# A change to a kernel

A Trainium2 kernel in Tile. Each change is traced through the code before it is run; then its result is given, and at the end why.

## The inputs

From the reference program:

~~~python
kernel_name = 'mk_gnn_ffn_d2_gnn_r32_6ed72a'
~~~

The reference program's inputs, by name, type and shape:

~~~text
x: float32 [3125, 256]
src: int32 [50000]
dst: int32 [50000]
edge_attr_3: float32 [50000, 3]
edge_type_64: int32 [50000]
L0_gnn_query_emb: float32 [256]
L0_gnn_Wq: float32 [256, 256]
L0_gnn_bq: float32 [256]
L0_gnn_Wk: float32 [256, 256]
L0_gnn_bk: float32 [256]
L0_gnn_Wv: float32 [256, 256]
L0_gnn_bv: float32 [256]
L0_gnn_rel_w: float32 [64, 64]
L0_gnn_Wo: float32 [256, 256]
L0_gnn_bo: float32 [256]
L0_gnn_gamma: float32 [256]
L0_gnn_beta: float32 [256]
L0_ffn_attention_mask: float32 [8, 1, 1, 128]
L0_ffn_wr: float32 [256, 1]
L0_ffn_br: float32 [1]
L0_ffn_w1: float32 [256, 1024]
L0_ffn_b1: float32 [1024]
L0_ffn_w2: float32 [1024, 256]
L0_ffn_b2: float32 [256]
L1_gnn_lin_src_w0: float32 [64, 64]
L1_gnn_lin_src_w1: float32 [64, 64]
L1_gnn_lin_dst_w0: float32 [64, 64]
L1_gnn_lin_dst_w1: float32 [64, 64]
L1_gnn_tp1_w00: float32 [64, 64]
L1_gnn_tp1_w11: float32 [64, 64]
L1_gnn_tp1_w01: float32 [64, 64]
L1_gnn_tp1_w10: float32 [64, 64]
L1_gnn_tp2_w00: float32 [64, 64]
L1_gnn_tp2_w11: float32 [64, 64]
L1_gnn_tp2_w01: float32 [64, 64]
L1_gnn_tp2_w10: float32 [64, 64]
L1_gnn_lin_hidden_w0: float32 [64, 64]
L1_gnn_lin_hidden_w1: float32 [64, 64]
L1_gnn_lin_scalar_w: float32 [64, 64]
L1_ffn_Wr: float32 [256, 8]
L1_ffn_W1s: float32 [256, 1024]
L1_ffn_b1s: float32 [1024]
L1_ffn_W2s: float32 [1024, 256]
L1_ffn_b2s: float32 [256]
L1_ffn_W1p: float32 [8, 256, 1024]
L1_ffn_b1p: float32 [8, 1024]
L1_ffn_W2p: float32 [8, 1024, 256]
L1_ffn_b2p: float32 [8, 256]
~~~

## The kernel

This version passes the check below. Parts that the changes do not touch are left out, as marked.

~~~python
import math
from contextlib import ExitStack
import numpy as np
import concourse.bass as bass
import concourse.tile as tile
from concourse import mybir
F32 = mybir.dt.float32
F32R = mybir.dt.float32r
BF = mybir.dt.bfloat16
I32 = mybir.dt.int32
AF = mybir.ActivationFunctionType
OP = mybir.AluOpType
AX = mybir.AxisListType
PSUM = bass.MemoryType.PSUM
DRAM = bass.MemoryType.DRAM
N, D, E = 3125, 256, 50000
NT = (N + 127) // 128
NPAD = NT * 128
LAST = N - (NT - 1) * 128
NS = 392
NG = NS // 4
NB = 8
NBAT = (NG + NB - 1) // NB
BIG = 3.0e38
PADV = 1 << 20
EPS = 1e-5
NSL, NST = 32, 28
def dap(a, off, ap):
    return bass.AP(tensor=a.tensor, offset=a.offset + off, ap=ap)
class Kern:
    def __init__(self, tc, a, out):
        self.tc, self.nc, self.a, self.out = tc, tc.nc, a, out
    def pool(self, name, bufs=1, space=None, ctx=None, side=None):
# ... lines 34 to 39 stand in the diff
        c = self.cp = self.pool("consts")
        self.dp = self.pool("dram", space=DRAM)
        ji = c.tile([128, 128], I32, name="ji")
        nc.gpsimd.iota(ji, pattern=[[1, 128]], base=0, channel_multiplier=-1)
        self.idf = c.tile([128, 128], F32, name="idf")
        nc.vector.tensor_scalar(self.idf, ji, 0.0, None, op0=OP.is_equal)
        self.idb = c.tile([128, 128], BF, name="idb")
        nc.vector.tensor_copy(self.idb, self.idf)
        self.iof = c.tile([128, 128], F32, name="iof")
        nc.gpsimd.iota(self.iof, pattern=[[1, 128]], base=0, channel_multiplier=0,
                       allow_small_or_imprecise_dtypes=True)
        self.iop = c.tile([128, 1], F32, name="iop")
        nc.gpsimd.iota(self.iop, pattern=[[1, 1]], base=0, channel_multiplier=1,
                       allow_small_or_imprecise_dtypes=True)
# ... lines 54 to 59 left out
        self.ones = c.tile([128, 128], F32, name="ones")
        nc.vector.memset(self.ones, 1.0)
    def split(self, pool, src, shape, name, bufs=None, lo_engine=None):
        nc = self.nc
        kw = {} if bufs is None else {"bufs": bufs}
        hi = pool.tile(shape, F32R, name=name + "h", **kw)
        lo = pool.tile(shape, F32R, name=name + "l", **kw)
        nc.scalar.copy(hi, src)
        (lo_engine or nc.vector).tensor_tensor(lo, src, hi.bitcast(F32), op=OP.subtract)
        return hi, lo
    def mm3(self, out, lh, ll, rh, rl, start, stop):
        nc = self.nc
# ... lines 72 to 91 stand in the diff
                nc.scalar.activation(y[:, t, :], x[:, t, :], AF.Identity, bias=mb[:, i:i + 1], scale=rs[:, i:i + 1])
            else:
                nc.vector.tensor_scalar(y[:, t, :], x[:, t, :], rs[:, i:i + 1], mb[:, i:i + 1],
                                        op0=OP.mult, op1=OP.add)
    def meta(self):
        nc, a, dp = self.nc, self.a, self.dp
        cp = self.mp = self.pool("metac")
        src, dst, typ, att = a["src"], a["dst"], a["edge_type_64"], a["edge_attr_3"]
        self.srcT = cp.tile([128, NS], I32, name="srcT")
# ... lines 101 to 105 left out
        self.sh = cp.tile([128, NS, 3], F32, name="sh")
# ... lines 107 to 117 left out
            def rows(dest, ap, w, wid, base=0):
                for j in range(3):
                    lo = 1 if (base < 0 and j == 0) else 0
                    nc.sync.dma_start(dest[lo:128, j, 0:wid], dap(ap, w * (128 * (128 * j + lo) + base),
                                                                 [[128 * w, 128 - lo], [1, wid]]))
                if base < 0:
                    nc.sync.dma_start(dest[0:1, 0, w:wid], dap(ap, 0, [[wid, 1], [1, wid - w]]))
                nc.sync.dma_start(dest[0:6, 3, 0:wid], dap(ap, w * (128 * 384 + base), [[128 * w, 6], [1, wid]]))
                k = w * (E - 128 * 390 - base)
                nc.sync.dma_start(dest[6:7, 3, 0:k], dap(ap, w * (128 * 390 + base), [[k, 1], [1, k]]))
# ... lines 128 to 166 left out
            dg = p.tile([128, 4, 128], F32, name="dg")
# ... lines 168 to 176 left out
                    pt = ps.tile([128, 128], F32, name="pt", tag="ps")
# ... lines 178 to 210 left out
            po = ps.tile([128, NG], F32, name="po", tag="ps")
# ... lines 212 to 249 left out
        nc, a, cp, dp = self.nc, self.a, self.cp, self.dp
        self.qtab = dp.tile([NPAD + 128, 256], F32, name="qtab")
        self.kvtab = dp.tile([NPAD, 512], F32, name="kvtab")
        self.nfd = dp.tile([NPAD, 256], F32, name="nfd")
# ... lines 254 to 258 left out
            nf = p.tile([128, NT, 256], F32, name="nf0")
# ... lines 260 to 292 left out
                    pt = ps.tile([128, 2, 128], F32, name="pt")
# ... lines 294 to 302 left out
                    kv = w.tile([128, 512], F32, name="kv")
# ... lines 304 to 308 left out
    def gnn0(self):
        nc, a, tc = self.nc, self.a, self.tc
        self.agg0 = self.dp.tile([N + 128, 264], F32, name="agg0")
        PF = 3
        with ExitStack() as ctx:
# ... lines 314 to 335 left out
            DG, TY, QW, KV, OT, OY, QE, RE, SC, EX, US, CV, PN, OH = ({} for _ in range(14))
# ... lines 337 to 372 left out
                    SC[b] = w2.tile([128, 4, 32], F32, name="sc")
# ... lines 374 to 406 left out
            def msteps(b):
# ... lines 408 to 440 left out
                scan(ff, PN[b][:, 0], st, CV[b][:, 0:1], False)
                scan(fb, PN[b][:, 1], st, CV[b][:, 1:2], True)
                nc.vector.tensor_tensor(ff, ff, fb, op=OP.max)
                nc.vector.tensor_tensor(ff, st, ff, op=OP.subtract)
                nc.scalar.activation(fb, ff, AF.Exp)
                ex = mi[:, 128:256]
                nc.tensor.transpose(ex, fb, self.idf)
# ... lines 448 to 472 stand in the diff
                PA[g] = pa
            def evac(g):
                AB[g] = w2.tile([128, 260], F32, name="ab")
                nc.scalar.copy(AB[g], PA.pop(g))
            def comb(g):
                b, i = divmod(g, NB)
                pu = PU[g] = p1.tile([128, 260], F32, name="pu")
                nc.tensor.matmul(pu, lhsT=TG.pop(g), rhs=AB.pop(g), start=True, stop=True)
                if g and i:
                    nc.tensor.matmul(pu[0:1, :], lhsT=self.oc[:, g:g + 1], rhs=US[g - 1], start=False, stop=True,
                                     skip_group_check=True)
                elif g:
# ... lines 485 to 493 stand in the diff
                rv = nc.sync.value_load(self.bg[0:1, g:g + 1], min_val=0, max_val=N)
                nc.sync.dma_start(self.agg0[bass.ds(rv, 128), 0:260], US[g])
            AB, PA = {}, {}
# ... lines 497 to 499 left out
            def pump():
                if mq and next(mq[0], mq) is mq:
                    mq.pop(0)
# ... lines 503 to 539 left out
    def tile_rows(self, t):
        return LAST if t == NT - 1 else 128
    def ffn_weights(self, p, w1, w2, name, stage, bufs=None):
        nc = self.nc
        kw = {} if bufs is None else {"bufs": bufs}
        res = []
        for nm, src, shape, pat in (("1", w1, [128, 2, 1024], "(c p) f -> p c f"),
                                    ("2", w2, [128, 8, 256], "(c p) f -> p c f")):
            f = stage.tile(shape, F32, name=name + nm + "f", tag="stage")
            nc.sync.dma_start(f, src.rearrange(pat, p=128))
            hi = p.tile(shape, F32R, name=name + nm + "h", **kw)
            lo = p.tile(shape, F32R, name=name + nm + "l", **kw)
            nc.scalar.copy(hi, f)
            nc.vector.tensor_tensor(lo, f, hi.bitcast(F32), op=OP.subtract)
            if nm == "1":
                res.append([lambda c, s, t=t: t[:, c, s] for t in (hi, lo)])
            else:
                res.append([lambda f, t=t: t[:, f, :] for t in (hi, lo)])
        return res
    def xsplit(self, w, ps, tiles, name):
        nc = self.nc
        n = 128 * len(tiles)
        pt = ps.tile([128, 2, 256], F32, name="pt")
        for i, xt in enumerate(tiles):
            for c in range(2):
                nc.tensor.transpose(pt[:, c, 128 * i:128 * i + 128], xt[:, 128 * c:128 * c + 128], self.idf)
        hi = w.tile([128, 2, 256], F32R, name=name + "h")
        lo = w.tile([128, 2, 256], F32R, name=name + "l")
        nc.scalar.copy(hi[:, :, 0:n], pt[:, :, 0:n])
        nc.vector.tensor_tensor(lo[:, :, 0:n], pt[:, :, 0:n], hi[:, :, 0:n].bitcast(F32), op=OP.subtract)
        return hi, lo, n
    def ffn(self, w, ph, py, xh, xl, n, w1, w2, b1, act, emit, bias=None):
        nc = self.nc
        hs = []
        for f2 in range(4):
            p = ph.tile([128, 2, 256], F32, name="ph")
            for k in range(2):
                f = 2 * f2 + k
                for c in range(2):
                    s = slice(128 * f, 128 * f + 128)
                    self.mm3(p[:, k, 0:n], w1[0](c, s), w1[1](c, s), xh[:, c, 0:n], xl[:, c, 0:n],
                             c == 0, c == 1)
            h = w.tile([128, 2, 256], F32, name="h")
# ... lines 583 to 590 stand in the diff
        y = py.tile([128, 2, 256], F32, name="py")
        for i in range(n // 128):
            if bias is not None:
                nc.tensor.matmul(y[:, i, :], lhsT=bias[0][i], rhs=bias[1], start=True, stop=False)
            for f in range(8):
                s = slice(128 * i, 128 * i + 128)
                hh, hl = hs[f // 2]
                self.mm3(y[:, i, :], hh[:, f % 2, s], hl[:, f % 2, s], w2[0](f), w2[1](f),
                         f == 0 and bias is None, f == 7)
            emit(i, y[:, i, :])
    def bcast(self, p, ap, n, name, eng=None):
# ... lines 602 to 743 stand in the diff
        self.ru = gp.tile([128, 128], F32, name="ru")
# ... lines 745 to 826 stand in the diff
        PF = 3
        with ExitStack() as ctx:
            ftp = self.pool("g1ft", bufs=PF + 4, ctx=ctx)
            w2 = self.pool("g1w2", bufs=2, ctx=ctx)
            w3 = self.pool("g1w3", bufs=3, ctx=ctx)
            pp = self.pool("g1pp", bufs=1, space=PSUM, ctx=ctx)
            FT, XT, HT, EO, G3, OR, OC_, AB, TG, US, PA, PU = ({} for _ in range(12))
# ... lines 834 to 839 left out
            def dots(g):
                sh = self.sh[:, 4 * g:4 * g + 4, :, None].to_broadcast([128, 4, 3, 64])
# ... lines 842 to 863 left out
                nm = w3.tile([128, 4], F32, name="nm")
# ... lines 865 to 895 left out
                pa = PA[g] = pp.tile([128, 256], F32, name="pa")
# ... lines 897 to 915 left out
                pu = PU[g] = pp.tile([128, 256], F32, name="pu")
# ... lines 917 to 978 left out
            pt = ps.tile([128, 2, 256], F32, name="pt")
# ... lines 980 to 988 left out
                    f = stg.tile([128, 1024], F32, name="stg")
# ... lines 990 to 1006 left out
                    ag = w.tile([128, 256], F32, name="ag", bufs=3)
# ... lines 1008 to 1014 left out
                    pl = ps.tile([128, 2, 256], F32, name="py")
# ... lines 1016 to 1025 left out
            cd = p.tile([128, 8, NT], F32, name="cd")
# ... lines 1027 to 1056 left out
            tri = p.tile([128, 128], F32, name="tri")
            nc.vector.tensor_scalar(tri, self.iof, self.iop, None, op0=OP.is_gt)
            fl = lambda x: x.rearrange("p e t -> p (e t)")
            pr = ps.tile([128, 2, 256], F32, name="pt")
# ... lines 1061 to 1110 left out
                pm = ps.tile([128, 2, 256], F32, name="pt")
# ... lines 1112 to 1127 left out
                def emit(i, y):
                    nc.vector.tensor_copy(yt[:, i, :], y)
                    if i:
                        nc.scalar.dma_start(self.ybuf[256 * s:256 * s + 256].rearrange("(i p) d -> p i d", p=128), yt)
# ... lines 1132 to 1164 left out
        nv = nc.values_load(self.badi, min_val=0, max_val=1 << 20)
# ... lines 1166 to 1217 left out
    def general0(self):
        nc, a = self.nc, self.a
        def body(p, ps, off, n, gather, across, eq, old):
# ... lines 1221 to 1230 left out
            sc = p.tile([128, 4], F32, name="gsc")
# ... lines 1232 to 1236 left out
            for h in range(4):
                nc.vector.tensor_tensor(t, msk, across(sc[:, h:h + 1]), op=OP.add)
                nc.vector.tensor_reduce(mx[:, h:h + 1], t, axis=AX.X, op=OP.max)
            new = p.tile([128, 264], F32, name="gnew")
            nc.vector.tensor_tensor(new[:, 260:264], mx, old[:, 260:264], op=OP.max)
            s1 = p.tile([128, 4], F32, name="gs1")
            nc.vector.tensor_tensor(s1, old[:, 260:264], new[:, 260:264], op=OP.subtract)
# ... lines 1244 to 1258 stand in the diff
    def general1(self):
        nc, a = self.nc, self.a
        def body(p, ps, off, n, gather, across, eq, old):
            ft = p.tile([128, 576], F32, name="gft")
            gather(ft[:, 0:512], self.ftab, 0)
# ... lines 1264 to 1315 left out
            pa = ps.tile([128, 256], F32, name="gpa1")
# ... lines 1317 to 1320 left out
    def body(self):
        ET = mybir.EngineType
        tc = self.tc
        with ExitStack() as outer:
            self.ctx = outer
            self.consts()
            with ExitStack() as ctx:
                self.ctx = ctx
                self.meta()
                self.qkv()
                with tc.manual_schedule(engines={ET.SP, ET.Pool}):
                    self.gnn0()
# ... lines 1333 to 1339 stand in the diff
                self.general1()
            self.ctx = outer
            self.moe()
NAMES = ["x", "src", "dst", "edge_attr_3", "edge_type_64"] + ["L0_gnn_" + k for k in (
    "query_emb", "Wq", "bq", "Wk", "bk", "Wv", "bv", "rel_w", "Wo", "bo", "gamma", "beta")] + [
    "L0_ffn_" + k for k in ("wr", "br", "w1", "b1", "w2", "b2")] + ["L1_gnn_" + k for k in (
    "lin_src_w0", "lin_src_w1", "tp1_w00", "tp1_w11", "tp1_w01", "tp1_w10", "tp2_w00", "tp2_w11", "tp2_w01",
    "tp2_w10", "lin_hidden_w0", "lin_hidden_w1", "lin_scalar_w")] + ["L1_ffn_" + k for k in (
# ... lines 1348 to 1362 left out
~~~

## The check

Each version is built for the chip and then run in the instruction-level simulator with its race detector on. The run must end, and the outputs must be finite and agree with the reference within bounds. A version can fail by a data race, a semaphore race, a deadlock, NaN or inf, wrong values, a read of memory that it has not written, or a refusal by the build. The simulator fills memory that was never written with NaN and refuses most reads of bytes that still belong to an earlier tile. Tile gives a tile its slot at its first write; tiles of one tag take their slots in the order in which the code first writes them, while other ready work may be reordered; a deadlock over slots is found when the kernel is built.

## Change 1, to the kernel above

~~~diff
--- before.py
+++ after.py
@@ -34,6 +34,8 @@
         kw = {} if space is None else {"space": space}
         if side is not None:
             kw["side"] = side
+        if space != DRAM:
+            kw["reuse_waits"] = "tile"
         return (ctx or self.ctx).enter_context(self.tc.tile_pool(name=name, bufs=bufs, **kw))
     def consts(self):
         nc = self.nc
@@ -72,20 +74,37 @@
         nc.tensor.matmul(out, lhsT=lh, rhs=rh, start=start, stop=False)
         nc.tensor.matmul(out, lhsT=lh, rhs=rl, start=False, stop=False)
         nc.tensor.matmul(out, lhsT=ll, rhs=rh, start=False, stop=stop)
+    def rsqrt(self, pool, v, n, nm):
+        nc = self.nc
+        i = pool.tile([128, n], I32, name=nm + "ri")
+        nc.vector.tensor_scalar(i, v.bitcast(I32), 1, None, op0=OP.arith_shift_right)
+        nc.vector.tensor_scalar(i, i, -1.0, float(0x5F3759DF), op0=OP.mult, op1=OP.add)
+        y = i.bitcast(F32)
+        t = pool.tile([128, n], F32, name=nm + "rt")
+        for _ in range(3):
+            nc.vector.scalar_tensor_tensor(t, y, -0.5, y, op0=OP.mult, op1=OP.mult)
+            nc.vector.tensor_tensor(t, t, v, op=OP.mult)
+            nc.vector.scalar_tensor_tensor(y, t, 1.5, y, op0=OP.add, op1=OP.mult)
+        return y
+    def stats(self, pool, tiles, nm):
+        nc = self.nc
+        n = len(tiles)
+        mv = pool.tile([128, n, 2], F32, name=nm + "mv")
+        for i, x in enumerate(tiles):
+            st = pool.tile([128, 6], F32, name=nm + "st", bufs=4)
+            nc.vector.bn_stats(st, x)
+            nc.vector.bn_aggr(mv[:, i, :], st)
+        v = pool.tile([128, n], F32, name=nm + "v")
+        nc.vector.tensor_scalar(v, mv[:, :, 1], EPS, None, op0=OP.add)
+        return mv[:, :, 0], self.rsqrt(pool, v, n, nm)
+    def shift(self, pool, mean, rs, nm):
+        mb = pool.tile([128, mean.shape[-1]], F32, name=nm + "mb")
+        self.nc.vector.scalar_tensor_tensor(mb, mean, -1.0, rs, op0=OP.mult, op1=OP.mult)
+        return mb
     def layernorm(self, pool, x, y, t0, t1, nm):
         nc = self.nc
-        n = t1 - t0
-        mv = pool.tile([128, n, 2], F32, name=nm + "mv")
-        for t in range(t0, t1):
-            st = pool.tile([128, 6], F32, name=nm + "st", bufs=4)
-            nc.vector.bn_stats(st, x[:, t, :])
-            nc.vector.bn_aggr(mv[:, t - t0, :], st)
-        rs = pool.tile([128, n], F32, name=nm + "rs")
-        nc.vector.tensor_scalar(rs, mv[:, :, 1], EPS, None, op0=OP.add)
-        nc.scalar.activation(rs, rs, AF.Sqrt)
-        nc.vector.reciprocal(rs, rs)
-        mb = pool.tile([128, n], F32, name=nm + "mb")
-        nc.vector.scalar_tensor_tensor(mb, mv[:, :, 0], -1.0, rs, op0=OP.mult, op1=OP.mult)
+        mean, rs = self.stats(pool, [x[:, t, :] for t in range(t0, t1)], nm)
+        mb = self.shift(pool, mean, rs, nm)
         for t in range(t0, t1):
             i = t - t0
             if t % 2:
@@ -448,25 +467,22 @@
                 yield
                 EX[b] = w3.tile([128, 4, 32], F32, name="ex")
                 nc.scalar.copy(fl(EX[b]), ex)
-            VE, TG, PU = {}, {}, {}
+            TG, PU = {}, {}
             def vex(g, half):
                 b, i = divmod(g, NB)
                 if half == 0:
-                    VE[g] = w2.tile([128, 4, 4, 65], F32, name="ve")
-                    nc.vector.tensor_copy(VE[g][:, :, :, 64],
+                    nc.vector.tensor_copy(KV[g][:, :, 252:256],
                                           EX[b][:, :, 4 * i:4 * i + 4].rearrange("p h s -> p s h"))
-                ve = VE[g]
                 for s in (2 * half, 2 * half + 1):
                     for h in range(4):
-                        nc.scalar.activation(ve[:, s, h, 0:64], KV[g][:, s, 256 + 64 * h:320 + 64 * h], AF.Copy,
-                                             scale=EX[b][:, h, 4 * i + s:4 * i + s + 1])
+                        v = KV[g][:, s, 256 + 64 * h:320 + 64 * h]
+                        nc.scalar.activation(v, v, AF.Copy, scale=EX[b][:, h, 4 * i + s:4 * i + s + 1])
             def aggr(g):
                 b, i = divmod(g, NB)
-                ve = VE.pop(g)
                 pa = p1.tile([128, 260], F32, name="pa")
                 for s in range(4):
                     nc.tensor.matmul(pa[32 * s:32 * s + 32, :], lhsT=OH[b][:, 4 * i + s, :],
-                                     rhs=ve[:, s].rearrange("p h d -> p (h d)"), start=True, stop=True,
+                                     rhs=KV[g][:, s, 252:512], start=True, stop=True,
                                      tile_position=(0, 32 * s))
                 TG[g] = w3.tile([128, 128], F32, name="tg")
                 nc.vector.tensor_scalar(TG[g], self.iof, self.valc[:, g:g + 1], None, op0=OP.is_equal)
@@ -485,9 +501,9 @@
                     of = w2.tile([128, 4], F32, name="of")
                     nc.vector.tensor_scalar(of, CV[b][:, 2:6], self.oc[:, g:g + 1], None, op0=OP.mult)
                     for h in range(4):
-                        nc.tensor.matmul(pu[0:1, 65 * h:65 * h + 65], lhsT=of[:, h:h + 1],
-                                         rhs=US[g - 1][:, 65 * h:65 * h + 65], start=False, stop=True,
-                                         skip_group_check=True)
+                        for sl in (slice(h, h + 1), slice(4 + 64 * h, 68 + 64 * h)):
+                            nc.tensor.matmul(pu[0:1, sl], lhsT=of[:, h:h + 1], rhs=US[g - 1][:, sl], start=False,
+                                             stop=True, skip_group_check=True)
             def fin(g):
                 US[g] = w3.tile([128, 260], F32, name="us")
                 nc.scalar.copy(US[g], PU.pop(g))
@@ -583,8 +599,8 @@
             for k in range(2):
                 f = 2 * f2 + k
                 nc.scalar.activation(h[:, k, 0:n], p[:, k, 0:n], act, bias=b1[:, f:f + 1])
-            hh = w.tile([128, 2, 256], F32R, name="hh", bufs=6)
-            hl = w.tile([128, 2, 256], F32R, name="hl", bufs=6)
+            hh = w.tile([128, 2, 256], F32R, name="hh", bufs=5)
+            hl = w.tile([128, 2, 256], F32R, name="hl", bufs=5)
             nc.scalar.copy(hh[:, :, 0:n], h[:, :, 0:n])
             nc.vector.tensor_tensor(hl[:, :, 0:n], h[:, :, 0:n], hh[:, :, 0:n].bitcast(F32), op=OP.subtract)
             hs.append((hh, hl))
@@ -602,142 +618,205 @@
         t = p.tile([128, n], F32, name=name)
         (eng or self.nc.sync).dma_start(t, dap(ap, 0, [[0, 128], [1, n]]))
         return t
-    def colload(self, p, ap, k, name):
+    def colload(self, p, ap, k, name, eng=None):
         t = p.tile([128, k], F32, name=name)
-        self.nc.sync.dma_start(t, dap(ap, 0, [[1, 128], [128, k]]))
+        (eng or self.nc.sync).dma_start(t, dap(ap, 0, [[1, 128], [128, k]]))
         return t
     def mid(self):
         nc, a, cp, dp = self.nc, self.a, self.cp, self.dp
         KK = 1561
         x2 = self.x2
+        self.ftab = dp.tile([NPAD, 512], F32, name="ftab")
         with ExitStack() as ctx:
             p = self.pool("mid", ctx=ctx)
+            ps = self.pool("midp", bufs=2, space=PSUM, ctx=ctx)
+            with ExitStack() as c2:
+                stg = self.pool("mids", ctx=c2)
+                wof = stg.tile([128, 2, 256], F32, name="wof")
+                nc.sync.dma_start(wof, a["L0_gnn_Wo"].rearrange("(c p) f -> p c f", p=128))
+                woh, wol = self.split(p, wof, [128, 2, 256], "wo")
+                w1, w2 = self.ffn_weights(p, a["L0_ffn_w1"], a["L0_ffn_w2"], "f0", stg)
+                wxh, wxl = self.g1weights(p, stg, ps)
             w = self.pool("midw", bufs=2, ctx=ctx)
-            stg = self.pool("mids", ctx=ctx)
-            ps = self.pool("midp", bufs=2, space=PSUM, ctx=ctx)
-            wof = stg.tile([128, 2, 256], F32, name="wof", tag="stage")
-            nc.sync.dma_start(wof, a["L0_gnn_Wo"].rearrange("(c p) f -> p c f", p=128))
-            woh, wol = self.split(p, wof, [128, 2, 256], "wo")
-            w1, w2 = self.ffn_weights(p, a["L0_ffn_w1"], a["L0_ffn_w2"], "f0", stg)
-            b1 = self.colload(p, a["L0_ffn_b1"], 8, "b1")
-            b2 = self.bcast(p, a["L0_ffn_b2"], 256, "b2")
-            bo = self.bcast(p, a["L0_gnn_bo"], 256, "bo")
-            gam = self.bcast(p, a["L0_gnn_gamma"], 256, "gam")
-            bet = self.bcast(p, a["L0_gnn_beta"], 256, "bet")
-            wr = self.bcast(p, a["L0_ffn_wr"], 256, "wr")
-            br = self.bcast(p, a["L0_ffn_br"], 1, "br")
+            q = nc.scalar
+            b1 = self.colload(p, a["L0_ffn_b1"], 8, "b1", q)
+            b2 = self.bcast(p, a["L0_ffn_b2"], 256, "b2", q)
+            bo = self.bcast(p, a["L0_gnn_bo"], 256, "bo", q)
+            gam = self.bcast(p, a["L0_gnn_gamma"], 256, "gam", q)
+            bet = self.bcast(p, a["L0_gnn_beta"], 256, "bet", q)
+            wr = self.bcast(p, a["L0_ffn_wr"], 256, "wr", q)
+            br = self.bcast(p, a["L0_ffn_br"], 1, "br", q)
             xu = p.tile([128, NT, 256], F32, name="xu")
-            r = x2
             wv = p.tile([128, NT], F32, name="wv")
             CH = 5
-            for t0 in range(0, NT, CH):
-                for t in range(t0, t0 + CH):
-                    rows = self.tile_rows(t)
-                    ag = w.tile([128, 4, 65], F32, name="ag", bufs=3)
-                    v = w.tile([128, 256], F32, name="v", bufs=3)
-                    nf = w.tile([128, 256], F32, name="nf", bufs=3)
-                    if rows < 128:
-                        nc.gpsimd.memset(ag, 0.0)
-                    nc.sync.dma_start(ag[:rows].rearrange("p h d -> p (h d)"), self.agg0[128 * t:128 * t + rows, 0:260])
-                    nc.sync.dma_start(v, self.kvtab[128 * t:128 * t + 128, 256:512])
-                    nc.sync.dma_start(nf, self.nfd[128 * t:128 * t + 128, :])
-                    no = w.tile([128, 4], F32, name="no", bufs=3)
-                    rd = w.tile([128, 4], F32, name="rd", bufs=3)
-                    nc.vector.tensor_scalar(no, ag[:, :, 64], 0.0, None, op0=OP.is_equal)
-                    nc.vector.tensor_tensor(rd, ag[:, :, 64], no, op=OP.add)
-                    nc.vector.reciprocal(rd, rd)
-                    m = w.tile([128, 256], F32, name="m", bufs=3)
-                    nc.vector.tensor_tensor(m.rearrange("p (h d) -> p h d", h=4), ag[:, :, 0:64],
-                                            rd[:, :, None].to_broadcast([128, 4, 64]), op=OP.mult)
-                    nc.vector.scalar_tensor_tensor(m, v, no[:, 0:1], m, op0=OP.mult, op1=OP.add)
-                    mh, ml, _ = self.xsplit(w, ps, [m], "m")
-                    po = ps.tile([128, 2, 256], F32, name="po")
-                    for c in range(2):
-                        self.mm3(po[:, 0, :], mh[:, c, 0:128], ml[:, c, 0:128], woh[:, c, :], wol[:, c, :],
-                                 c == 0, c == 1)
-                    nc.gpsimd.tensor_tensor(nf, nf, bo, op=OP.add)
-                    nc.vector.tensor_tensor(r[:, t, :], po[:, 0, :], nf, op=OP.add)
-                self.layernorm(w, r, r, t0, t0 + CH, "lnr")
-                for t in range(t0, t0 + CH):
-                    rows = self.tile_rows(t)
-                    x = w.tile([128, 256], F32, name="xin", bufs=3)
-                    if rows < 128:
-                        nc.gpsimd.memset(x, 0.0)
-                    nc.sync.dma_start(x[:rows], a["x"][128 * t:128 * t + rows, :])
-                    nc.gpsimd.tensor_tensor(x, x, bet, op=OP.add)
-                    nc.vector.tensor_tensor(r[:, t, :], r[:, t, :], gam, op=OP.mult)
-                    nc.vector.tensor_tensor(r[:, t, :], r[:, t, :], x, op=OP.add)
-                self.layernorm(w, r, xu, t0, t0 + CH, "lnu")
-                for t in range(t0, t0 + CH):
+            def front(t0):
+                ld = {}
+                for n_ in ("ag", "v", "nf", "x"):
+                    ld[n_] = w.tile([128, CH, 260 if n_ == "ag" else 256], F32, name=n_,
+                                    bufs=1 if n_ in ("v", "nf") else 2)
+                rows = lambda ap: ap.rearrange("(t p) d -> p t d", p=128)
+                full = CH if t0 + CH < NT else CH - 1
+                r0, r1 = 128 * t0, 128 * (t0 + full)
+                for n_, ap in (("ag", self.agg0[:, 0:260]), ("x", a["x"])):
+                    if full < CH:
+                        nc.gpsimd.memset(ld[n_][:, full, :], 0.0)
+                        nc.sync.dma_start(ld[n_][:LAST, full, :], ap[r1:N])
+                    nc.sync.dma_start(ld[n_][:, 0:full, :], rows(ap[r0:r1]))
+                nc.sync.dma_start(ld["v"], rows(self.kvtab[r0:r0 + 128 * CH, 256:512]))
+                nc.sync.dma_start(ld["nf"], rows(self.nfd[r0:r0 + 128 * CH, :]))
+                den, m = ld["ag"][:, :, 0:4], ld["ag"][:, :, 4:260]
+                no = w.tile([128, CH, 4], F32, name="no")
+                rd = w.tile([128, CH, 4], F32, name="rd")
+                nc.vector.tensor_scalar(no, den, 0.0, None, op0=OP.is_equal)
+                nc.vector.tensor_tensor(rd, den, no, op=OP.add)
+                nc.vector.reciprocal(rd, rd)
+                for i in range(CH):
+                    nc.scalar.activation(ld["v"][:, i, :], ld["v"][:, i, :], AF.Copy, scale=no[:, i, 0:1])
+                m4 = m.rearrange("p t (h d) -> p t h d", h=4)
+                nc.vector.tensor_tensor(m4, m4, rd[:, :, :, None].to_broadcast([128, CH, 4, 64]), op=OP.mult)
+                nc.gpsimd.tensor_tensor(m, m, ld["v"], op=OP.add)
+                nc.gpsimd.tensor_tensor(ld["nf"], ld["nf"], bo[:, None, :].to_broadcast([128, CH, 256]), op=OP.add)
+                nc.gpsimd.tensor_tensor(ld["x"], ld["x"], bet[:, None, :].to_broadcast([128, CH, 256]), op=OP.add)
+                for i0 in range(0, CH, 2):
+                    k = min(2, CH - i0)
+                    mh, ml, _ = self.xsplit(w, ps, [m[:, i0 + j, :] for j in range(k)], "x")
+                    po = ps.tile([128, 2, 256], F32, name="po", bufs=1)
+                    for j in range(k):
+                        s = slice(128 * j, 128 * j + 128)
+                        for c in range(2):
+                            self.mm3(po[:, j, :], mh[:, c, s], ml[:, c, s], woh[:, c, :], wol[:, c, :],
+                                     c == 0, c == 1)
+                    nc.vector.tensor_tensor(x2[:, t0 + i0:t0 + i0 + k, :], po[:, 0:k, :], ld["nf"][:, i0:i0 + k, :],
+                                            op=OP.add)
+                T = range(t0, t0 + CH)
+                mean, rs = self.stats(w, [x2[:, t, :] for t in T], "s1")
+                nm = w.tile([128, CH], F32, name="nm")
+                nc.vector.tensor_scalar(nm, mean, -1.0, None, op0=OP.mult)
+                for i, t in enumerate(T):
+                    nc.vector.scalar_tensor_tensor(x2[:, t, :], x2[:, t, :], nm[:, i:i + 1], gam,
+                                                   op0=OP.add, op1=OP.mult)
+                    nc.vector.scalar_tensor_tensor(x2[:, t, :], x2[:, t, :], rs[:, i:i + 1], ld["x"][:, i, :],
+                                                   op0=OP.mult, op1=OP.add)
+                mean, rs = self.stats(w, [x2[:, t, :] for t in T], "s2")
+                mb = self.shift(w, mean, rs, "s2")
+                for i, t in enumerate(T):
+                    nc.scalar.activation(xu[:, t, :], x2[:, t, :], AF.Identity, bias=mb[:, i:i + 1],
+                                         scale=rs[:, i:i + 1])
                     j = w.tile([128, 256], F32, name="junk")
                     nc.vector.scalar_tensor_tensor(j, xu[:, t, :], 1.0, wr, op0=OP.mult, op1=OP.mult,
                                                    accum_out=wv[:, t:t + 1])
-            nc.vector.tensor_scalar(wv, wv, br, None, op0=OP.add)
-            wk = p.tile([128, NT], F32, name="wk")
-            pad = p.tile([128, 1], F32, name="pad")
-            nc.vector.tensor_scalar(pad, self.iop, LAST - 0.5, -BIG, op0=OP.is_gt, op1=OP.mult)
-            nc.vector.tensor_copy(wk, wv)
-            nc.vector.tensor_tensor(wk[:, NT - 1:NT], wk[:, NT - 1:NT], pad, op=OP.add)
-            wb = p.tile([128, NT, 128], F32, name="wb")
-            for t0 in range(0, NT, 4):
-                n = min(4, NT - t0)
-                pt = ps.tile([128, 4, 128], F32, name="pt")
-                for k in range(n):
-                    nc.tensor.transpose(pt[:, k, :], wk[:, t0 + k:t0 + k + 1].to_broadcast([128, 128]), self.idf)
-                nc.scalar.copy(wb[:, t0:t0 + n, :], pt[:, 0:n, :])
-            cnt = p.tile([128, NT], F32, name="cnt")
-            for t in range(NT):
-                j = w.tile([128, NT * 128], BF, name="junkb", bufs=1)
-                nc.vector.tensor_scalar(j, wb.rearrange("p t q -> p (t q)"), wk[:, t:t + 1], 0.0, op0=OP.is_gt,
-                                        op1=OP.add, accum_out=cnt[:, t:t + 1])
-            cand = p.tile([128, NT], F32, name="cand")
-            nc.vector.tensor_scalar(cand, cnt, KK - 0.5, None, op0=OP.is_lt)
-            cc = p.tile([128, NT], F32, name="cc")
-            nc.vector.tensor_scalar(cc, cnt, 1.0, None, op0=OP.add)
-            nc.vector.tensor_tensor(cc, cc, cand, op=OP.mult)
-            c1 = p.tile([128, 1], F32, name="c1")
-            nc.vector.tensor_reduce(c1, cc, axis=AX.X, op=OP.max)
-            pt = ps.tile([128, 4, 128], F32, name="pt")
-            nc.tensor.transpose(pt[:, 0, :], c1.to_broadcast([128, 128]), self.idf)
-            am = p.tile([128, 1], F32, name="am")
-            nc.vector.tensor_reduce(am, pt[:, 0, :], axis=AX.X, op=OP.max)
-            eq = p.tile([128, NT], F32, name="eq")
-            nc.vector.tensor_scalar(eq, cc, am, None, op0=OP.is_equal)
-            tri = p.tile([128, 128], F32, name="tri")
-            nc.vector.tensor_scalar(tri, self.iof, self.iop, None, op0=OP.is_gt)
-            pp = ps.tile([128, 4, 128], F32, name="pt")
-            nc.tensor.matmul(pp[:, 0, 0:NT], lhsT=tri, rhs=eq, start=True, stop=True)
-            nc.tensor.matmul(pp[:, 1, 0:NT], lhsT=self.ones, rhs=eq, start=True, stop=True)
-            ex = p.tile([128, NT + 1], F32, name="exs")
-            zz = p.tile([128, NT], F32, name="zz")
-            nc.vector.memset(ex, 0.0)
-            nc.vector.memset(zz, 1.0)
-            nc.vector.tensor_tensor_scan(ex[:, 1:], zz, pp[:, 1, 0:NT], 0.0, op0=OP.mult, op1=OP.add)
-            pos = p.tile([128, NT], F32, name="pos")
-            nc.vector.tensor_tensor(pos, pp[:, 0, 0:NT], ex[:, 0:NT], op=OP.add)
-            lim = p.tile([128, 1], F32, name="lim")
-            nc.vector.tensor_scalar(lim, am, -1.0, KK + 1.0 - 0.5, op0=OP.mult, op1=OP.add)
-            nc.vector.tensor_scalar(pos, pos, lim, None, op0=OP.is_lt)
-            nc.vector.tensor_tensor(pos, pos, eq, op=OP.mult)
-            sel = p.tile([128, NT], F32, name="sel")
-            nc.vector.tensor_scalar(sel, cc, am, None, op0=OP.is_lt)
-            nc.vector.tensor_tensor(sel, sel, cand, op=OP.mult)
-            nc.vector.tensor_tensor(sel, sel, pos, op=OP.add)
-            nc.vector.tensor_tensor(sel, sel, wv, op=OP.mult)
-            for t0 in range(0, NT, 2):
+                    nc.gpsimd.tensor_tensor(x2[:, t, :], x2[:, t, :], xu[:, t, :], op=OP.add)
+            def ffn0(t0):
                 ts = [t for t in (t0, t0 + 1) if t < NT]
-                xh, xl, n = self.xsplit(w, ps, [xu[:, t, :] for t in ts], "m")
-                def emit(i, y, ts=ts):
-                    t = ts[i]
-                    yb = w.tile([128, 256], F32, name="yb")
-                    nc.vector.tensor_tensor(yb, y, b2, op=OP.add)
-                    nc.gpsimd.tensor_tensor(xu[:, t, :], xu[:, t, :], x2[:, t, :], op=OP.add)
-                    nc.vector.scalar_tensor_tensor(x2[:, t, :], yb, sel[:, t:t + 1], xu[:, t, :],
+                xh, xl, n = self.xsplit(w, ps, [xu[:, t, :] for t in ts], "x")
+                def emit(i, y):
+                    nc.vector.tensor_tensor(xu[:, ts[i], :], y, b2, op=OP.add)
+                self.ffn(w, ps, ps, xh, xl, n, w1, w2, b1, AF.Gelu_apprx_tanh, emit)
+            def topk():
+                nc.vector.tensor_scalar(wv, wv, br, None, op0=OP.add)
+                wk = p.tile([128, NT], F32, name="wk")
+                pad = p.tile([128, 1], F32, name="pad")
+                nc.vector.tensor_scalar(pad, self.iop, LAST - 0.5, -BIG, op0=OP.is_gt, op1=OP.mult)
+                nc.vector.tensor_copy(wk, wv)
+                nc.vector.tensor_tensor(wk[:, NT - 1:NT], wk[:, NT - 1:NT], pad, op=OP.add)
+                wb = p.tile([128, NT, 128], F32, name="wb")
+                for t0 in range(0, NT, 4):
+                    n = min(4, NT - t0)
+                    pt = ps.tile([128, 4, 128], F32, name="pt")
+                    for k in range(n):
+                        nc.tensor.transpose(pt[:, k, :], wk[:, t0 + k:t0 + k + 1].to_broadcast([128, 128]), self.idf)
+                    nc.scalar.copy(wb[:, t0:t0 + n, :], pt[:, 0:n, :])
+                pi = p.tile([128, 1], I32, name="tpi")
+                nc.vector.tensor_copy(pi, self.iop)
+                pre = p.tile([128, 1], I32, name="tpre")
+                nc.vector.memset(pre, 0)
+                cd = p.tile([128, 1], I32, name="tcd")
+                tm = p.tile([128, 1], I32, name="ttm")
+                ct = p.tile([128, 1], F32, name="tct")
+                dg = p.tile([128, 1], I32, name="tdg")
+                junk = p.tile([128, NT * 128], BF, name="junkb")
+                def to_float(o, key):
+                    nc.vector.tensor_scalar(o, key, 31, None, op0=OP.arith_shift_right)
+                    nc.vector.tensor_scalar(o, o, 0, None, op0=OP.bitwise_not)
+                    nc.vector.tensor_scalar(o, o, -2147483648, None, op0=OP.bitwise_or)
+                    nc.vector.tensor_tensor(o, o, key, op=OP.bitwise_xor)
+                for sh, dig in ((25, 128), (18, 128), (11, 128), (4, 128), (0, 16)):
+                    nc.vector.tensor_scalar(cd, pi, sh, None, op0=OP.logical_shift_left)
+                    nc.vector.tensor_tensor(cd, cd, pre, op=OP.bitwise_or)
+                    to_float(tm, cd)
+                    nc.vector.tensor_scalar(junk, wb.rearrange("p t q -> p (t q)"), tm.bitcast(F32), 0.0, op0=OP.is_ge,
+                                            op1=OP.add, accum_out=ct)
+                    nc.vector.tensor_scalar(ct, ct, KK - 0.5, None, op0=OP.is_gt)
+                    nc.vector.memset(ct[0:1, :], 0.0)
+                    pt = ps.tile([128, 4, 128], F32, name="pt")
+                    nc.tensor.matmul(pt[:, 0, 0:1], lhsT=self.ones[0:dig, :], rhs=ct[0:dig, :], start=True, stop=True)
+                    nc.vector.tensor_copy(dg, pt[:, 0, 0:1])
+                    nc.vector.tensor_scalar(dg, dg, sh, None, op0=OP.logical_shift_left)
+                    nc.vector.tensor_tensor(pre, pre, dg, op=OP.bitwise_or)
+                to_float(tm, pre)
+                thr = tm.bitcast(F32)
+                eq = p.tile([128, NT], F32, name="eq")
+                nc.vector.tensor_scalar(eq, wk, thr, None, op0=OP.is_equal)
+                sel = p.tile([128, NT], F32, name="sel")
+                ngt = p.tile([128, 1], F32, name="ngt")
+                nc.vector.tensor_scalar(sel, wk, thr, 0.0, op0=OP.is_gt, op1=OP.add, accum_out=ngt)
+                tri = p.tile([128, 128], F32, name="tri")
+                nc.vector.tensor_scalar(tri, self.iof, self.iop, None, op0=OP.is_gt)
+                pp = ps.tile([128, 4, 128], F32, name="pt")
+                nc.tensor.matmul(pp[:, 0, 0:NT], lhsT=tri, rhs=eq, start=True, stop=True)
+                nc.tensor.matmul(pp[:, 1, 0:NT], lhsT=self.ones, rhs=eq, start=True, stop=True)
+                nc.tensor.matmul(pp[:, 2, 0:1], lhsT=self.ones, rhs=ngt, start=True, stop=True)
+                ex = p.tile([128, NT + 1], F32, name="exs")
+                nc.vector.memset(ex, 0.0)
+                nc.vector.tensor_tensor_scan(ex[:, 1:], self.ones[:, 0:NT], pp[:, 1, 0:NT], 0.0,
+                                             op0=OP.mult, op1=OP.add)
+                pos = p.tile([128, NT], F32, name="pos")
+                nc.vector.tensor_tensor(pos, pp[:, 0, 0:NT], ex[:, 0:NT], op=OP.add)
+                nc.vector.tensor_scalar(pos, pos, pp[:, 2, 0:1], KK - 0.5, op0=OP.add, op1=OP.is_lt)
+                nc.vector.tensor_tensor(pos, pos, eq, op=OP.mult)
+                nc.vector.tensor_tensor(sel, sel, pos, op=OP.add)
+                nc.vector.tensor_tensor(sel, sel, wv, op=OP.mult)
+                return sel
+            def back(T, sel):
+                for t in T:
+                    nc.vector.scalar_tensor_tensor(x2[:, t, :], xu[:, t, :], sel[:, t:t + 1], x2[:, t, :],
                                                    op0=OP.mult, op1=OP.add)
-                self.ffn(w, ps, ps, xh, xl, n, w1, w2, b1, AF.Gelu_apprx_tanh, emit)
-    def g1prep(self):
+                mean, rs = self.stats(w, [x2[:, t, :] for t in T], "s3")
+                mb = self.shift(w, mean, rs, "s3")
+                for i, t in enumerate(T):
+                    f = xu[:, t, :]
+                    nc.scalar.activation(f, x2[:, t, :], AF.Identity, bias=mb[:, i:i + 1], scale=rs[:, i:i + 1])
+                    nc.gpsimd.tensor_tensor(x2[:, t, :], x2[:, t, :], f, op=OP.add)
+                fh, fl, _ = self.xsplit(w, ps, [xu[:, t, :] for t in T], "x")
+                po = ps.tile([128, 2, 256], F32, name="po", bufs=1)
+                row = w.tile([128, 2, 512], F32, name="row")
+                for i, t in enumerate(T):
+                    s = slice(128 * i, 128 * i + 128)
+                    for c in range(2):
+                        self.mm3(po[:, i, :], fh[:, c, s], fl[:, c, s], wxh[:, c, :], wxl[:, c, :], c == 0, c == 1)
+                    nc.gpsimd.tensor_copy(row[:, i, 0:192].rearrange("p (m u) -> p m u", m=3),
+                                          xu[:, t, 64:256].rearrange("p (u m) -> p m u", m=3))
+                    nc.gpsimd.tensor_copy(row[:, i, 448:512], xu[:, t, 0:64])
+                k = len(T)
+                nc.scalar.copy(row[:, 0:k, 192:448], po[:, 0:k, :])
+                nc.sync.dma_start(self.ftab[128 * T[0]:128 * (T[0] + k)].rearrange("(t p) d -> p t d", p=128),
+                                  row[:, 0:k, :])
+            order = []
+            nf0 = 0
+            for c in range(NT // CH):
+                front(CH * c)
+                while c < NT // CH - 1 and 2 * nf0 + 2 <= CH * (c + 1):
+                    ffn0(2 * nf0)
+                    nf0 += 1
+            sel = topk()
+            NB2 = (NT + 1) // 2
+            done = 0
+            for i in range(nf0, NB2):
+                ffn0(2 * i)
+            for i in range(NB2):
+                back([t for t in (2 * i, 2 * i + 1) if t < NT], sel)
+    def g1weights(self, keep, p, ps):
         nc, a, dp = self.nc, self.a, self.dp
-        self.ftab = dp.tile([NPAD, 512], F32, name="ftab")
         gp = self.mp
         self.wab = gp.tile([128, 128], F32, name="wab")
         self.lsc = gp.tile([128, 64], F32, name="lsc")
@@ -745,82 +824,61 @@
         wxd = dp.tile([256, 256], F32, name="wxd")
         im, it, s3 = 1.0 / 8.0, 1.0 / math.sqrt(128.0), 1.0 / math.sqrt(3.0)
         c1 = im * im * it
-        x2 = self.x2
-        with ExitStack() as ctx:
-            p = self.pool("g1s", ctx=ctx)
-            w = self.pool("g1sw", bufs=2, ctx=ctx)
-            ps = self.pool("g1sp", bufs=2, space=PSUM, ctx=ctx)
-            M = {}
-            for n_ in ("lin_src_w0", "lin_src_w1", "tp1_w00", "tp1_w11", "tp1_w01", "tp1_w10", "tp2_w00", "tp2_w11",
-                       "tp2_w01", "tp2_w10", "lin_hidden_w0", "lin_hidden_w1"):
-                M[n_] = p.tile([64, 64], F32, name=n_)
-                nc.sync.dma_start(M[n_], a["L1_gnn_" + n_])
-            for k in range(2):
-                nc.sync.dma_start(self.lsc[64 * k:64 * k + 64, :], a["L1_gnn_lin_scalar_w"])
-            nc.vector.tensor_scalar(self.lsc[0:64], self.lsc[0:64], im, None, op0=OP.mult)
-            nc.vector.tensor_scalar(self.lsc[64:128], self.lsc[64:128], 0.01, -im, op0=OP.mult, op1=OP.mult)
-            def prod(lhsT, rhs, name, scale, out=None):
-                m, n = lhsT.shape[-1], rhs.shape[-1]
-                q = ps.tile([128, 128], F32, name="q")
-                nc.tensor.matmul(q[:m, :n], lhsT=lhsT, rhs=rhs, start=True, stop=True)
-                t = p.tile([m, n], F32, name=name) if out is None else out
-                nc.vector.tensor_scalar(t, q[:m, :n], scale, None, op0=OP.mult)
-                return t
-            def tr(x, name):
-                q = ps.tile([128, 128], F32, name="q")
-                nc.tensor.transpose(q[:64, :64], x, self.idf[0:64, 0:64])
-                t = p.tile([64, 64], F32, name=name)
-                nc.vector.tensor_copy(t, q[:64, :64])
-                return t
-            l0, l1 = tr(M["lin_src_w0"], "l0t"), tr(M["lin_src_w1"], "l1t")
-            zab = p.tile([64, 128], F32, name="zab")
-            prod(M["tp1_w00"], l0, "", c1, zab[:, 0:64])
-            prod(M["tp1_w11"], l1, "", c1 * s3, zab[:, 64:128])
-            prod(zab, M["lin_hidden_w0"], "", 1.0, self.wab[:, 0:64])
-            nc.vector.tensor_scalar(self.wab[:, 64:128], self.wab[:, 0:64], -1.0, None, op0=OP.mult)
-            wabT = prod(M["lin_hidden_w0"], zab, "wabT", 1.0)
-            zc = prod(M["tp1_w01"], l0, "zc", c1)
-            zd = prod(M["tp1_w10"], l1, "zd", c1)
-            wcT = p.tile([64, 128], F32, name="wcT")
-            nc.vector.memset(wcT, 0.0)
-            prod(M["lin_hidden_w1"], zc, "", 1.0, wcT[:, 0:64])
-            wdT = p.tile([64, 128], F32, name="wdT")
-            nc.vector.memset(wdT, 0.0)
-            prod(M["lin_hidden_w1"], zd, "", 1.0, wdT[:, 64:128])
-            t11 = p.tile([64, 64], F32, name="t11")
-            nc.vector.tensor_scalar(t11, M["tp2_w11"], s3, None, op0=OP.mult)
-            for o_, l2, r1, r2 in ((0, wdT, M["tp2_w00"], t11), (64, wcT, M["tp2_w01"], M["tp2_w10"])):
-                q = ps.tile([128, 128], F32, name="q")
-                nc.tensor.matmul(q[:, 0:64], lhsT=wabT, rhs=r1, start=True, stop=False)
-                nc.tensor.matmul(q[:, 0:64], lhsT=l2, rhs=r2, start=False, stop=True)
-                nc.vector.tensor_scalar(self.ru[:, o_:o_ + 64], q[:, 0:64], it, None, op0=OP.mult)
-            r2 = prod(wcT[:, 0:64], t11, "r2", it)
-            u3 = prod(wdT[:, 64:128], M["tp2_w10"], "u3", it)
-            z = p.tile([128, 512], F32, name="zz")
-            nc.gpsimd.memset(z, 0.0)
-            nc.sync.dma_start(wxd.rearrange("(c p) f -> p c f", p=128), z.rearrange("p (c f) -> p c f", c=2))
-            nc.sync.dma_start(wxd[0:64, 192:256], r2)
-            for m in range(3):
-                nc.sync.dma_start(dap(wxd, (64 + m) * 256 + 64 * m, [[768, 64], [1, 64]]), u3)
-            wx = p.tile([128, 2, 256], F32, name="wx")
-            nc.sync.dma_start(wx, wxd.rearrange("(c p) f -> p c f", p=128))
-            wxh, wxl = self.split(p, wx, [128, 2, 256], "wx")
-            CH = 5
-            f = p.tile([128, NT, 256], F32, name="f")
-            for t0 in range(0, NT, CH):
-                self.layernorm(w, x2, f, t0, t0 + CH, "ln2")
-                for t in range(t0, t0 + CH):
-                    fh, fl, _ = self.xsplit(w, ps, [f[:, t, :]], "f")
-                    q = ps.tile([128, 256], F32, name="qx")
-                    for c in range(2):
-                        self.mm3(q, fh[:, c, 0:128], fl[:, c, 0:128], wxh[:, c, :], wxl[:, c, :], c == 0, c == 1)
-                    row = w.tile([128, 512], F32, name="row")
-                    nc.gpsimd.tensor_copy(row[:, 0:192].rearrange("p (m u) -> p m u", m=3),
-                                          f[:, t, 64:256].rearrange("p (u m) -> p m u", m=3))
-                    nc.scalar.copy(row[:, 192:448], q)
-                    nc.gpsimd.tensor_copy(row[:, 448:512], f[:, t, 0:64])
-                    nc.sync.dma_start(self.ftab[128 * t:128 * t + 128, :], row)
-                    nc.gpsimd.tensor_tensor(x2[:, t, :], x2[:, t, :], f[:, t, :], op=OP.add)
+        M = {}
+        for n_ in ("lin_src_w0", "lin_src_w1", "tp1_w00", "tp1_w11", "tp1_w01", "tp1_w10", "tp2_w00", "tp2_w11",
+                   "tp2_w01", "tp2_w10", "lin_hidden_w0", "lin_hidden_w1"):
+            M[n_] = p.tile([64, 64], F32, name=n_)
+            nc.sync.dma_start(M[n_], a["L1_gnn_" + n_])
+        for k in range(2):
+            nc.sync.dma_start(self.lsc[64 * k:64 * k + 64, :], a["L1_gnn_lin_scalar_w"])
+        nc.vector.tensor_scalar(self.lsc[0:64], self.lsc[0:64], im, None, op0=OP.mult)
+        nc.vector.tensor_scalar(self.lsc[64:128], self.lsc[64:128], 0.01, -im, op0=OP.mult, op1=OP.mult)
+        def prod(lhsT, rhs, name, scale, out=None):
+            m, n = lhsT.shape[-1], rhs.shape[-1]
+            q = ps.tile([128, 128], F32, name="po", bufs=1)
+            nc.tensor.matmul(q[:m, :n], lhsT=lhsT, rhs=rhs, start=True, stop=True)
+            t = p.tile([m, n], F32, name=name) if out is None else out
+            nc.vector.tensor_scalar(t, q[:m, :n], scale, None, op0=OP.mult)
+            return t
+        def tr(x, name):
+            q = ps.tile([128, 128], F32, name="po", bufs=1)
+            nc.tensor.transpose(q[:64, :64], x, self.idf[0:64, 0:64])
+            t = p.tile([64, 64], F32, name=name)
+            nc.vector.tensor_copy(t, q[:64, :64])
+            return t
+        l0, l1 = tr(M["lin_src_w0"], "l0t"), tr(M["lin_src_w1"], "l1t")
+        zab = p.tile([64, 128], F32, name="zab")
+        prod(M["tp1_w00"], l0, "", c1, zab[:, 0:64])
+        prod(M["tp1_w11"], l1, "", c1 * s3, zab[:, 64:128])
+        prod(zab, M["lin_hidden_w0"], "", 1.0, self.wab[:, 0:64])
+        nc.vector.tensor_scalar(self.wab[:, 64:128], self.wab[:, 0:64], -1.0, None, op0=OP.mult)
+        wabT = prod(M["lin_hidden_w0"], zab, "wabT", 1.0)
+        zc = prod(M["tp1_w01"], l0, "zc", c1)
+        zd = prod(M["tp1_w10"], l1, "zd", c1)
+        wcT = p.tile([64, 128], F32, name="wcT")
+        nc.vector.memset(wcT, 0.0)
+        prod(M["lin_hidden_w1"], zc, "", 1.0, wcT[:, 0:64])
+        wdT = p.tile([64, 128], F32, name="wdT")
+        nc.vector.memset(wdT, 0.0)
+        prod(M["lin_hidden_w1"], zd, "", 1.0, wdT[:, 64:128])
+        t11 = p.tile([64, 64], F32, name="t11")
+        nc.vector.tensor_scalar(t11, M["tp2_w11"], s3, None, op0=OP.mult)
+        for o_, l2, r1, r2 in ((0, wdT, M["tp2_w00"], t11), (64, wcT, M["tp2_w01"], M["tp2_w10"])):
+            q = ps.tile([128, 128], F32, name="po", bufs=1)
+            nc.tensor.matmul(q[:, 0:64], lhsT=wabT, rhs=r1, start=True, stop=False)
+            nc.tensor.matmul(q[:, 0:64], lhsT=l2, rhs=r2, start=False, stop=True)
+            nc.vector.tensor_scalar(self.ru[:, o_:o_ + 64], q[:, 0:64], it, None, op0=OP.mult)
+        r2 = prod(wcT[:, 0:64], t11, "r2", it)
+        u3 = prod(wdT[:, 64:128], M["tp2_w10"], "u3", it)
+        z = p.tile([128, 512], F32, name="zz")
+        nc.gpsimd.memset(z, 0.0)
+        nc.sync.dma_start(wxd.rearrange("(c p) f -> p c f", p=128), z.rearrange("p (c f) -> p c f", c=2))
+        nc.sync.dma_start(wxd[0:64, 192:256], r2)
+        for m in range(3):
+            nc.sync.dma_start(dap(wxd, (64 + m) * 256 + 64 * m, [[768, 64], [1, 64]]), u3)
+        wx = p.tile([128, 2, 256], F32, name="wx")
+        nc.sync.dma_start(wx, wxd.rearrange("(c p) f -> p c f", p=128))
+        return self.split(keep, wx, [128, 2, 256], "wx")
     def gnn1(self):
         nc, a, tc = self.nc, self.a, self.tc
         self.agg1 = self.dp.tile([N + 128, 256], F32, name="agg1")
@@ -1244,15 +1302,15 @@
             nc.scalar.activation(s1, s1, AF.Exp)
             nc.vector.tensor_tensor(sc, sc, new[:, 260:264], op=OP.subtract)
             nc.scalar.activation(sc, sc, AF.Exp)
-            ve = p.tile([128, 4, 65], F32, name="gve")
-            nc.vector.tensor_tensor(ve[:, :, 0:64], kv[:, 256:512].rearrange("p (h d) -> p h d", h=4),
+            v4 = lambda x: x.rearrange("p (h d) -> p h d", h=4)
+            nc.vector.tensor_tensor(v4(kv[:, 256:512]), v4(kv[:, 256:512]),
                                     sc[:, :, None].to_broadcast([128, 4, 64]), op=OP.mult)
-            nc.vector.tensor_copy(ve[:, :, 64], sc)
+            nc.vector.tensor_copy(kv[:, 252:256], sc)
             pa = ps.tile([128, 260], F32, name="gpa")
-            nc.tensor.matmul(pa, lhsT=eq, rhs=ve.rearrange("p h d -> p (h d)"), start=True, stop=True)
-            nv = new[:, 0:260].rearrange("p (h d) -> p h d", h=4)
-            nc.vector.tensor_tensor(nv, old[:, 0:260].rearrange("p (h d) -> p h d", h=4),
-                                    s1[:, :, None].to_broadcast([128, 4, 65]), op=OP.mult)
+            nc.tensor.matmul(pa, lhsT=eq, rhs=kv[:, 252:512], start=True, stop=True)
+            nc.vector.tensor_tensor(new[:, 0:4], old[:, 0:4], s1, op=OP.mult)
+            nc.vector.tensor_tensor(v4(new[:, 4:260]), v4(old[:, 4:260]),
+                                    s1[:, :, None].to_broadcast([128, 4, 64]), op=OP.mult)
             nc.vector.tensor_tensor(new[:, 0:260], new[:, 0:260], pa, op=OP.add)
             return new
         self.general(264, body)
@@ -1333,7 +1391,6 @@
                 self.general0()
                 self.x2 = self.pool("xp", ctx=outer, side="right").tile([128, NT, 256], F32, name="x2")
                 self.mid()
-                self.g1prep()
                 self.zfill()
                 with tc.manual_schedule(engines={ET.SP, ET.Pool}):
                     self.gnn1()
~~~

### Trace

1. Hunks in order.
- `pool`: adds `kw["reuse_waits"] = "tile"` for every SBUF and PSUM pool.
- `rsqrt`, `stats`, `shift`: replace Sqrt plus reciprocal; tags `ri`, `rt`, `mv`, `st` (4 bufs), `v`, `mb`.
- `vex`/`aggr`: the VE tile goes; KV[g] is scaled in place, columns 252:256 take the exponentials.
- `comb`: column order 4 sums then 4x64.
- `ffn`: hh, hl from 6 to 5 bufs.
- `mid`: chunked loads, FFN before selection, a radix threshold, fused `back`; PSUM tag `po` with 1 buf.
- `g1weights`: g1prep's weight part, run early in `mid`.
- `general0`: same column order. `body`: g1prep call goes.

2. Does `rsqrt` converge? `i = v>>1` on raw bits, then `i*-1.0 + 0x5F3759DF` in fp32. The Trainium skill says the Vector ALU is exact only below 2^24, so the guess loses some low bits near 5e8, roughly 64 units in a mantissa of 2^23. The guess stays within about 3.5 per cent. Each trip forms t = -0.5*y*y, t*v, y = (t+1.5)*y, which is Newton; three trips give about 2e-3, 5e-6, then fp32 rounding. v has EPS added, so it is positive. `y = i.bitcast(F32)` aliases a tile already written. Closes.

3. Column layout. `KV[g][:, s, 252:512]` is 260 wide: 4 exponentials, then 256 scaled values. `pa` [128,260] gets columns 0:4 sums, 4:260 values. In `comb`, slices `h` and `4+64h : 68+64h` cover 4 + 256 = 260, each weighted by `of[:, h]`. `fin` stores 0:260; `front` reads `den = 0:4`, `m = 4:260`. `general0` writes `new[:, 0:4]` and `4:260`, and keeps the max at 260:264. All printed users agree.

4. Are K columns 252:256 destroyed before being read? The write copies from `EX[b]`, which comes from `fb`, which comes from the scores of the whole batch b; the scores of group g were therefore already formed from KV[g]. In `general0` the copy stands after `sc` has been used for scores. The in-place ScalarE `v -> v` has equal patterns. The race closes by data dependence.

5. KV lifetime. KV[g] was last read by `vex`, now by the matmuls of `aggr`. Could a gather into a later KV slot, in fixed order on Pool, wait on an `aggr` that needs something behind it? KV's buf count and the pump order are in lines left out. What the matmuls of `aggr` read in print is OH[b] and KV[g], and `VE` with 2 bufs already tied `aggr` closely behind `vex`. Nothing printed makes a cycle; this stays a residual risk.

6. hh/hl at 5 bufs. One `ffn` call holds hs[0..3], 4 slots. The next call's f2=0 takes slot 4; f2=1 waits for hs[0], whose last reader is the earlier call's y matmul at i=1, f=1. That does not depend on the new call's tiles. No cycle.

7. PSUM in `midp`: pt 2, po 1, ph 2, py 2, that is 7 banks; the old one had 8. `po` at 1 buf in g1weights: each q is evacuated by tensor_scalar or tensor_copy before the next q's first write, and q's pair of matmuls is finished first. In `front`, j=0's six matmuls end before j=1's start=True clears the bank's bits; the Trainium skill says data survives that clear. Closes.

8. `front` bounds. Chunk t0=0: full=5, rows 0:640. Chunk t0=10: rows 1280:1920. Chunk t0=20: full=4, rows 2560:3072 plus 3072:3125, 53 = LAST rows into slot 4, memset to 0 first. kvtab and nfd reach 2560+640 = 3200 = NPAD. Every element of the four tiles is written. For den = 0, no=1, rd=1 and m = 0 + v; otherwise v*0. Pad rows stay finite. xsplit for i0 = 0, 2, 4 with k = 2, 2, 1 copies only 0:128 in the last, and only that is read.

9. Norm algebra. (x - mean)*gam, then *rs + (x_in + bet): same as before. xu = LN(x2), wv dots it with wr, x2 += xu on GpSimd. `ffn0` later overwrites xu with y+b2; the readers of old xu (junk, add, transposes) precede it in code, and Tile orders write-after-read. `back` gives xu*sel + x2, equal to the old x2 + xu + sel*yb.

10. FFN coverage. c=0: ffn0 pairs 0,1 (4 <= 5). c=1: up to pair 4. c=2: 6 (14 <= 15). c=3: nf0 = 10. c=4 skipped; after `topk`, i = 10, 11, 12, the last with t=24 only. All 25 tiles are done before `back`.

11. Threshold search. Shifts 25,18,11,4,0 with 7+7+7+7+4 = 32 bits. `to_float`: top bit set gives key^0x80000000, else ~key, the ordered float map; the skill says bit operations pass raw bits. First digit, p=0: key 0 becomes 0xFFFFFFFF, a NaN scalar; does it spread? is_ge yields a 0/1 result, and `memset(ct[0:1])` overwrites that count. p=1 gives 0xFDFFFFFF and p=127 gives 0x7E000000, both finite. Later p=0 is `pre`. The indicators are monotone, so the ones-matmul over 1..dig-1 counts the digit; for the last digit only partitions 0..15 enter. The result is the largest T with count >= 1561, the KK-th value.

12. Ties: pos = rank among equals + ngt total < KK-0.5, the old `lim` rewritten. `pp[:, 2, 0:1]` is a pointer scalar in PSUM beside an SBUF tensor; the skill does not count pointer scalars toward the one-PSUM-input limit. pp columns are all written before being read. sel*wv last.

13. `back`: T pairs, last [24]; row columns 0:192, 192:448, 448:512 all written for k tiles, ftab rows 3072:3200 at the end. wxh/wxl live in `p`, so closing `stg` does not free them. wab, lsc, ru come from `self.mp`, still open.

14. SBUF. mid p: 4+32+4 weights, 5 broadcasts, 25 xu, 12.5 wb, 6.25 junkb, about 1.5 small: near 90 KiB. midw: ag 10.2, v 5, nf 5, x 10, xh/xl 8, junk 2, h 4, hh/hl 20, row 8, small 1: near 73. x2 25. About 188 KiB plus consts and metac, partly left out; the usable size is about 208 KiB, so the total cannot be formed.

15. Forecast. No printed line yields a certain fault. The riskiest new access is the in-place overwrite of KV columns 252:256, closed by EX[b] depending on all scores of the batch. Residual risks are the KV slot lifetime, the SBUF total and the NaN scalar. A pass is expected.

Verdict before the run: it passes the check (chance of passing: 73 in 100).

### Result

The version produced NaN or inf.

~~~text
NonfiniteError: ttm_14103 has 1 nan elements, 0.78125%
~~~

## Trying a fix

Step 11 found this NaN scalar but took the reset of `ct` as enough. `ttm` is `tm`, [128, 1], so one element is 0.78125%: partition 0 at shift 25. The float read itself is refused; partition 0 needs a finite probe first, since its count is discarded anyway.

~~~diff
--- before.py
+++ after.py
@@ -745,4 +745,5 @@
                     nc.vector.tensor_tensor(cd, cd, pre, op=OP.bitwise_or)
                     to_float(tm, cd)
+                    nc.vector.memset(tm[0:1, :], 0)
                     nc.vector.tensor_scalar(junk, wb.rearrange("p t q -> p (t q)"), tm.bitcast(F32), 0.0, op0=OP.is_ge,
                                             op1=OP.add, accum_out=ct)
~~~

Partition 0 then holds 0.0 for each of the five digits, and its count is still zeroed before the ones-matmul, so the digits do not change. The other first probes, 0xFDFFFFFF to 0x7E000000, are finite, and the later ones share the prefix of an ordinary score. The final `to_float(tm, pre)` rewrites the whole tile. No space is added. The risk left is a fault in `back` or later, which this stop may have hidden. Chance of passing: 85 in 100.

The patched version passed the check.

The run confirms that the stop came from partition 0's probe; the patched version was not run on a chip. The patch only quiets the check: partition 0's count is cleared either way, so the threshold is unchanged. It keeps the whole change and adds one small memset to each of five trips. Setting `pi[0:1, :]` to 1 once, before the loop, would also keep the probe finite; no run tried that.

## Why change 1 failed

The deciding rule is the check's own, shown by the message and the passing run together: a NaN read as a float by a VectorE instruction on the way fails the run, even where nothing later uses the result. In the patched version `to_float` still writes the same bits into `tm`; only the float read of them is gone.

Before the change these lines were protected because the count took its scalars from `wk[:, t:t + 1]`, finite scores and pads, and built no float from an integer key.

The code settles that a chip would lose nothing (not run): `junk` is never read, and the Trainium skill's page on the Vector engine says that its lanes are independent, so the NaN stays on partition 0. Checker only.

The trace in hindsight. Step 11 went wrong in its closing, not in its arithmetic. Its question "does it spread?" tests whether the final values suffer. It assumed that the check looks only at what survives, though the check lists NaN or inf as a failure without limiting it to the outputs. Nothing lies between `to_float(tm, cd)` and the `tensor_scalar` that takes `tm.bitcast(F32)`. Those two adjacent lines, with `pre` set by `memset(pre, 0)` and `pi` copied from `self.iop`, show the NaN operand on every schedule.

Step 15 then listed "the NaN scalar" as a residual risk beside the KV lifetime and the SBUF total, though it was certain, and wrote "No printed line yields a certain fault", although step 11 had found the NaN operand in printed lines.

To carry over. When integer keys are bitcast to float and read by a float instruction on VectorE, work out the pattern at the extreme keys, 0 included: a NaN operand there fails this check at the read, even where its result is later overwritten.
